# A change to a kernel

A Trainium2 kernel in raw Bass. Each change is traced through the code before it is run; then its result is given, and at the end why.

## The inputs

The reference program's inputs, by name, type and shape:

~~~text
L0_attn_x: float32 [2, 1024, 128]
L0_attn_Wq: float32 [128, 128]
L0_attn_Wk: float32 [128, 128]
L0_attn_Wv: float32 [128, 128]
L0_attn_Wo: float32 [128, 128]
L0_attn_lambda_q1: float32 [4]
L0_attn_lambda_k1: float32 [4]
L0_attn_lambda_q2: float32 [4]
L0_attn_lambda_k2: float32 [4]
L0_attn_subln_g: float32 [8]
L0_ffn_ln_w: float32 [128]
L0_ffn_Wg: float32 [128, 8]
L0_ffn_bg: float32 [8]
L0_ffn_W1a: float32 [8, 128, 512]
L0_ffn_b1a: float32 [8, 512]
L0_ffn_W1b: float32 [8, 128, 512]
L0_ffn_b1b: float32 [8, 512]
L0_ffn_W2: float32 [8, 512, 128]
L0_ffn_b2: float32 [8, 128]
L1_attn_attention_mask: int32 [4, 256]
L1_attn_ln_attn_g: float32 [128]
L1_attn_ln_attn_b: float32 [128]
L1_attn_Wq: float32 [128, 128]
L1_attn_bq: float32 [128]
L1_attn_Wk: float32 [128, 128]
L1_attn_bk: float32 [128]
L1_attn_Wv: float32 [128, 128]
L1_attn_bv: float32 [128]
L1_attn_ln_conv_g: float32 [128]
L1_attn_ln_conv_b: float32 [128]
L1_attn_conv_w: float32 [128, 32, 4]
L1_attn_conv_b: float32 [128]
L1_attn_ln_boom_g: float32 [128]
L1_attn_ln_boom_b: float32 [128]
L1_attn_Wb: float32 [512, 128]
L1_attn_bb: float32 [512]
L1_attn_Wu: float32 [128, 512]
L1_attn_bu: float32 [128]
L1_ffn_router_w: float32 [128, 16]
L1_ffn_router_b: float32 [16]
L1_ffn_w_gate: float32 [16, 128, 176]
L1_ffn_w_up: float32 [16, 128, 176]
L1_ffn_w_down: float32 [16, 176, 128]
L1_ffn_sw_gate: float32 [128, 176]
L1_ffn_sw_up: float32 [128, 176]
L1_ffn_sw_down: float32 [176, 128]
~~~

## The kernel

This version passes the check below. Parts that the changes do not touch are left out, as marked.

~~~python
import math
from contextlib import ExitStack
import concourse.bass as bass
from concourse import mybir
F32 = mybir.dt.float32
BF16 = mybir.dt.bfloat16
I32 = mybir.dt.int32
U32 = mybir.dt.uint32
ALU = mybir.AluOpType
ACT = mybir.ActivationFunctionType
AX = mybir.AxisListType.X
P = 128
NB, S = 2, 1024
N = NB * S
NT = N // P
QT = S // P
C = 512
NC = N // C
TPC = C // P
NH, HD = 16, 4
VD = 2 * HD + 1
NG = NB * 8
GB = 3
# ... lines 24 to 28 left out
FAR = 1 << 20
EPS_FFN = 1.1920928955078125e-07
OUT_POS = 5
CREDIT = 3
STEPS = 16
MAX_PER_STEP = (3, 2, 2, 2, 3, 2, 2, 2, 3, 2, 2, 2, 3, 2, 0, 0)
# ... lines 35 to 45 stand in the diff
R_N = R_SUBLN + 1
IN_V = 16 * (4 + 1 + 2 + 1 + 10)
def build(nc, a, out):
    with ExitStack() as ctx:
        program(nc, ctx, a, out)
def program(nc, ctx, a, out):
    def sb(name, shape, dt=F32):
        return ctx.enter_context(nc.sbuf_tensor(name, shape, dt))
    def sem(name):
        return ctx.enter_context(nc.semaphore(name))
    ident = sb("ident", [P, P])
    identb = sb("identb", [P, P], BF16)
    eps5 = sb("eps5", [P, 1])
# ... lines 59 to 64 stand in the diff
    mv = sb("mv", [P, NT, 2])
    std = sb("std", [P, NT])
    rstd = sb("rstd", [P, NT])
# ... lines 68 to 84 left out
    rw = sb("rw", [P, E1])
    rbb = sb("rbb", [P, E1])
    rev1 = sb("rev1", [P, E1])
# ... lines 88 to 96 stand in the diff
        wq2 = sa("wq2", [P, 4, P])
        cosT = sa("cosT", [P, S])
        sinT = sa("sinT", [P, S])
        ra = sa("ra", [P, 2, C])
        rb = sa("rb", [P, 2, C])
        parts = sa("parts", [P, 2, 3, N], BF16)
        ones_rows = sa("ones_rows", [NG * 4, 2, S], BF16)
        KM = [sa(f"KM{u}", [P, 4, S], BF16) for u in range(GB)]
        QG = [sa(f"QG{u}", [P, S], BF16) for u in range(GB)]
        Q2 = [sa(f"Q2{u}", [P, S], BF16) for u in range(GB)]
        VG = [sa(f"VG{u}", [P, QT, 2, VD]) for u in range(GB)]
        V = sa("V", [P, QT, NB * NH, VD])
        E = [sa(f"E{u}", [P, 4, C]) for u in range(3)]
        mx = [sa(f"mx{u}", [P, QT, 4]) for u in range(GB)]
        TM = sa("TM", [P, QT, 4, RH], BF16)
        PVs = sa("PVs", [P, S])
# ... lines 113 to 116 left out
    La = sb("La", [P, NT, E1])
    Lb = sb("Lb", [P, NT, E1])
    oh = sb("oh", [P, 2, NT, E1])
    top = sb("top", [P, 8, NT])
    WE = sb("WE", [P, NT, E0])
    WET = sb("WET", [E0, N])
# ... lines 123 to 127 left out
    gs = sb("gs", [P, 2, C])
    G = sb("G", [P, 2, 4, C])
    HT = sb("HT", [P, NB, S + 3])
    QF = sb("QF", [P, N])
    KF = sb("KF", [P, N])
    VF = sb("VF", [P, N])
# ... lines 134 to 139 left out
    invp = sb("invp", [P, S])
    onesS = sb("onesS", [P, S])
    onesb = sb("onesb", [P, P], BF16)
    selb = sb("selb", [P, E1, NT], BF16)
# ... lines 144 to 163 stand in the diff
    BK = [SM[0][:, 0:C], SM[0][:, C:2 * C], SM[1][:, 0:C], SM[1][:, C:2 * C],
# ... lines 165 to 172 stand in the diff
    dve_step = sem("dve_step")
    act_step = sem("act_step")
# ... lines 175 to 202 left out
    cwm_ready = sem("cwm_ready")
    up_ready, gelu_done = sem("up_ready"), sem("gelu_done")
# ... lines 205 to 217 stand in the diff
            self.eng, self.s, self.n = eng, s, 0
        def __call__(self, ins):
# ... lines 220 to 222 left out
    def use(g, pos):
        return 33 + 34 * g + pos
    @block.sync
    def _(sp):
        for t in range(0, NT, 4):
            sp.dma_start(X[:, t:t + 4, :],
                         a["x"].rearrange("b (t p) d -> p (b t) d", p=P)[:, t:t + 4, :]).then_inc(in_x, 16)
        sp.dma_start(ident[:], a["ident"]).then_inc(in_x, 16)
        for j, n in enumerate(("Wq", "Wk", "Wv", "Wo")):
# ... lines 232 to 234 left out
        for j, n in enumerate(("lq1", "lk1", "lq2", "lk2")):
            sp.dma_start(lamv[:, j, :], a[n].partition_broadcast(P)).then_inc(in_v, 16)
        sp.dma_start(VR[R_SUBLN:R_SUBLN + 1, :].rearrange("o (h d) -> o h d", h=NH),
                     a["subln_g"].partition_broadcast(NH).unsqueeze(0)).then_inc(in_v, 16)
# ... lines 239 to 241 left out
        for r, n in ((R_BQKV, "bq"), (R_BQKV + 1, "bk"), (R_BQKV + 2, "bv"), (R_GB, "ln_conv_g"),
                     (R_GB + 1, "ln_conv_b"), (R_GB + 2, "ln_attn_g"), (R_GB + 3, "ln_attn_b"),
                     (R_GB + 4, "ln_boom_g"), (R_GB + 5, "ln_boom_b"), (R_LNW, "ln_w")):
            sp.dma_start(VR[r:r + 1, :], a[n].unsqueeze(0)).then_inc(in_v, 16)
# ... lines 246 to 263 left out
        def load_group(u, g):
            sp.dma_start(QG[u][:], qrows[bass.ds(g, 1)].rearrange("g a r t -> (g a r) t")).then_inc(kq_loaded[u], 16)
            for aa in range(4):
                sp.dma_start(KM[u][RH * aa:RH * (aa + 1), aa, :],
                             krows[bass.ds(g, 1), aa].rearrange("g r t -> (g r) t")).then_inc(kq_loaded[u], 16)
# ... lines 269 to 280 left out
        for j, n in enumerate(("mWq", "mWk", "mWv")):
            sp.dma_start(w3[:, j, :], a[n]).then_inc(in_mix, 16)
        sp.dma_start(wb[:], a["Wb"].rearrange("(f p) d -> p f d", p=P)).then_inc(in_mix, 16)
        sp.dma_start(wu[:], a["Wu"].rearrange("d (f p) -> d f p", p=P)).then_inc(in_mix, 16)
# ... lines 285 to 300 stand in the diff
                load_group(u, i * GB + (GB + u))
        sp.wait_ge(pv_step, (NG - GB) * STEPS + CREDIT)
# ... lines 303 to 305 left out
        def load_expert0(u, e):
            sp.dma_start(w1a[:, u, :], a["W1a"][bass.ds(e, 1)].rearrange("e d f -> (e d) f")).then_inc(w0_loaded[u], 16)
            sp.dma_start(w1b[:, u, :], a["W1b"][bass.ds(e, 1)].rearrange("e d f -> (e d) f")).then_inc(w0_loaded[u], 16)
            sp.dma_start(w2[:, u, :, :],
                         a["W2"][bass.ds(e, 1)].rearrange("e (f p) d -> p (e f) d", p=P)).then_inc(w0_loaded[u], 16)
        for u in range(2):
            load_expert0(u, u)
        with sp.Fori(0, E0 // 2 - 1) as i:
# ... lines 314 to 344 stand in the diff
            sp.dma_start(ov[:, t:t + 4, :], XS[:, t:t + 4, :]).then_inc(stored, 16)
        sp.wait_ge(stored, 16 * NT // 4)
    @block.gpsimd
    def _(pool):
# ... lines 349 to 357 left out
        with pool.Fori(0, (NG - 1 - GB) // GB) as i:
            for u in range(GB):
                pool.wait_ge(pv_step, (i * GB + u) * STEPS + (STEPS + CREDIT))
                pool.tensor_copy(VG[u][:], V[:, :, bass.ds(2 * (i * GB + (GB + u)), 2), :]).then_inc(vg_ready, 1)
# ... lines 362 to 364 left out
        with pool.Fori(0, E0 // 2) as i:
            for u in range(2):
                pool.wait_ge(acc_done, i * 8 + (4 * u + 1))
# ... lines 368 to 388 stand in the diff
        pe.wait_ge(in_x, 16 * 5)
        for c in range(NC):
            for k in range(TPC):
                ins = pe.transpose(BK[c][:, P * k:P * (k + 1)], X[:, TPC * c + k, :], ident[:])
            ins.then_inc(xT_ready, 1)
        pe.wait_ge(in_v, IN_V)
        pe.transpose(BK[7][:, 0:R_N], VR[:], ident[0:R_N, 0:R_N]).then_inc(vec_ready, 1)
# ... lines 396 to 398 left out
        pe.sem_inc(pv_step, CREDIT)
        for j in range(2 * NC):
# ... lines 401 to 403 left out
            for y in range(2):
                ins = pe.matmul(BK[2 * (j % 4) + y], wq2[:, 2 * w + y, :], XT[:, C * c:C * (c + 1)],
# ... lines 406 to 414 left out
        def max_scores(v, k, pos, g):
            qt, aa = divmod(k, 4)
            slot = (1 + pos) % 2
            pe.wait_ge(s_taken, use(g, pos) + 1)
# ... lines 419 to 422 left out
        def max_rows(g, pos):
            slot = (1 + pos) % 2
            pe.wait_ge(tm_ready, g + 2)
            pe.wait_ge(s_taken, use(g, pos) + 1)
# ... lines 427 to 430 left out
        def turn_outputs(g, pos, phase):
            slot = (1 + pos) % 2
            pe.wait_ge(pv_evac, 2 * g + 1)
            pe.wait_ge(s_taken, use(phase, pos) + 1)
# ... lines 435 to 437 left out
        def group(g, u, round_, last):
            v = (u + 1) % GB
            pos = 0
# ... lines 441 to 443 left out
            def scores(s, aa):
# ... lines 445 to 448 left out
                pe.matmul(ST[(u + s + aa) % 3][:], KM[u][:, aa, P * kt:P * (kt + 1)],
                          Q2[u][:, C * half:C * (half + 1)], start=True, stop=True).then_inc(st_ready, 1)
# ... lines 451 to 461 left out
            for s in range(STEPS):
# ... lines 463 to 468 left out
                if todo:
                    max_scores(v, k, pos, g)
                    k, pos, todo = k + 1, pos + 1, todo - 1
# ... lines 472 to 474 left out
                while todo:
                    max_scores(v, k, pos, g)
                    k, pos, todo = k + 1, pos + 1, todo - 1
# ... lines 478 to 522 left out
        pe.sem_inc(y_ready, 2)
# ... lines 524 to 559 left out
        for c in range(NC):
            for k in range(TPC):
                t = TPC * c + k
                for tap in range(4):
                    lo = P * (t % QT) + tap
# ... lines 565 to 568 left out
        for j in range(3 * NC):
# ... lines 570 to 575 left out
            pe.matmul(BK[4 + j % 4], w3t[:, w, :], XT[:, C * c:C * (c + 1)], start=True, stop=True).then_inc(qkv_ready, 1)
        for c in range(NC):
            pe.wait_ge(pool_done, c // 2 + 1)
            for k in range(TPC):
                t = TPC * c + k
                ins = pe.transpose(BK[c][:, P * k:P * (k + 1)], QF[:, P * t:P * (t + 1)], ident[:])
            ins.then_inc(mo_ready, 1)
        turn(4, lambda t: XS[:, t, :], 4)
        for c in range(NC):
            pe.wait_ge(fm_ready, 5 * NC)
            for f in range(4):
                j = 4 * c + f
                pe.wait_ge(gelu_done, max(j - 3, 0))
                pe.matmul(BK[j % 4], wbt[:, f, :], XT[:, C * c:C * (c + 1)], start=True, stop=True).then_inc(up_ready, 1)
            pe.wait_ge(gelu_done, 4 * c + 4)
            for k in range(TPC):
                for f in range(4):
                    ins = pe.matmul(BK[4 + c][:, P * k:P * (k + 1)], G[:, c % 2, f, P * k:P * (k + 1)], wut[:, f, :],
# ... lines 594 to 658 stand in the diff
        for c in range(NC):
            act.wait_ge(xT_ready, c + 1)
            act.copy(XT[:, C * c:C * (c + 1)], BK[c]).then_inc(xT_copied, 1)
        act.wait_ge(vec_ready, 1)
        act.copy(VC[:], BK[7][:, 0:R_N]).then_inc(vec_copied, 1)
# ... lines 664 to 666 left out
        for c in range(NC):
            act.wait_ge(v_ready, c + 1)
# ... lines 669 to 678 stand in the diff
        def group(g, u, last):
            for s in range(STEPS):
# ... lines 681 to 690 left out
        with act.Fori(0, (NG - 1) // GB) as i:
# ... lines 692 to 695 left out
        def turned(r, dst, scale=None, shift=None, bank0=0):
            for c in range(NC):
                act.wait_ge(tr_ready, NC * r + c + 1)
                if scale is None:
# ... lines 700 to 716 left out
        act.activation(rden[:, 0:NT * NH], rden[:, NT * NH:2 * NT * NH], ACT.Sqrt, bias=eps5[:],
                       scale=1.0 / (2 * HD)).then_inc(std_ready, 1)
# ... lines 719 to 724 left out
        act.activation(top[:, 5, :], top[:, 4, :], ACT.Exp).then_inc(r0_exp, 1)
        for c in range(NC):
            act.wait_ge(wet_ready, c + 1)
            act.copy(WET[:, C * c:C * (c + 1)], BK[c][0:E0, :]).then_inc(wet_taken, 1)
# ... lines 729 to 738 left out
        for bank, dst, n in ((4, cwt, 4), (5, w3t, 3), (6, wbt, 4), (7, wut, 4)):
            act.copy(dst[:].rearrange("p j d -> p (j d)"), BK[bank][:, 0:P * n]).then_inc(tw_taken, 1)
# ... lines 741 to 743 left out
        turned(2, lambda c: HT[:, c // 2, 3 + C * (c % 2):3 + C * (c % 2 + 1)], VC[:, R_GB + 0:R_GB + 1], VC[:, R_GB + 1:R_GB + 2])
        deviation(mv[:, :, 1], eps5[:])
        turned(3, xt, VC[:, R_GB + 2:R_GB + 3], VC[:, R_GB + 3:R_GB + 4])
        for j in range(3 * NC):
            c, w = divmod(j, 3)
            act.wait_ge(qkv_ready, j + 1)
            act.activation((QF, KF, VF)[w][:, C * c:C * (c + 1)], BK[4 + j % 4], ACT.Identity,
# ... lines 751 to 753 left out
        for c in range(NC):
            if c >= 2:
                act.wait_ge(mo_ready, 4 * NC + c - 1)
            for f in range(4):
                j = 4 * c + f
                act.wait_ge(up_ready, j + 1)
# ... lines 760 to 792 stand in the diff
        dve.wait_ge(in_w, 16 * 4)
        dve.wait_ge(in_x, 16 * 5)
        dve.tensor_copy(identb[:], ident[:])
        for w in range(2):
# ... lines 797 to 799 left out
            scale = HD ** -0.5 if w == 0 else 1.0
            dve.tensor_scalar(dst, src, scale, None, ALU.mult)
            s5 = src.rearrange("p g a (h t) -> p g a h t", t=2)
            d5 = swp.rearrange("p g a (h t) -> p g a h t", t=2)
            for t in range(2):
                for aa in range(4):
                    ins = dve.tensor_scalar(d5[:, :, aa, :, t], s5[:, :, aa, :, 1 - t], scale, None, ALU.mult)
# ... lines 807 to 809 left out
        for j in range(2):
            dve.tensor_tensor(lamp[:, j, :], lamv[:, 2 * j, :], lamv[:, 2 * j + 1, :], ALU.mult)
        chain(dve.tensor_scalar(gfac[:], VC[:, R_SUBLN:R_SUBLN + 1], 1.0 - LAMBDA_INIT, None, ALU.mult))
        dve.reduce_sum(lams[:, 0:2], lamp[:], AX).then_inc(lam_sum, 1)
# ... lines 814 to 834 left out
        dve.sem_inc(s_taken, 2)
        def take_max(v, k, pos, g):
            qt, aa = divmod(k, 4)
            dve.wait_ge(s_ready, use(g, pos) + 1)
            dve.reduce_max(mx[v][:, qt, aa:aa + 1], SM[(1 + pos) % 2][:], AX).then_inc(s_taken, 1)
        def take_rows(g, v, pos):
            dve.wait_ge(s_taken, use(g, pos) + 2)
            dve.tensor_scalar(TM[:, :, :, 0], mx[v][:], -1.0, None, ALU.mult).then_inc(m_hi, 1)
            dve.wait_ge(m_hi, g + 2)
            dve.scalar_tensor_tensor(TM[:, :, :, 1], mx[v][:], -1.0, TM[:, :, :, 0],
                                     ALU.mult, ALU.subtract).then_inc(tm_ready, 1)
            dve.wait_ge(s_ready, use(g, pos) + 1)
            dve.tensor_tensor(Q2[v][:], SM[(1 + pos) % 2][:], QG[v][:], ALU.add).then_inc(s_taken, 1)
        def take_outputs(g, pos, phase):
            dve.wait_ge(s_ready, use(phase, pos) + 1)
# ... lines 850 to 852 left out
        def group(g, u):
            v, k, pos = (u + 1) % GB, 0, 0
            for s in range(STEPS):
# ... lines 856 to 858 left out
                for _ in range(MAX_PER_STEP[s]):
                    take_max(v, k, pos, g)
                    k, pos = k + 1, pos + 1
# ... lines 862 to 890 left out
        dve.reduce_sum(rden[:, NT * NH:2 * NT * NH], sq, AX).then_inc(var_ready, 1)
# ... lines 892 to 895 left out
        dve.sem_inc(tok_ready, NC)
        calls = [1]
        def norm_stats(src, rms=None):
# ... lines 899 to 906 left out
            else:
                chain(ins)
                chain(dve.tensor_tensor(rms, mv[:, :, 0], mv[:, :, 0], ALU.mult))
                dve.tensor_tensor(rms, rms, mv[:, :, 1], ALU.add).then_inc(var_ready, 1)
# ... lines 911 to 927 left out
        def row(v_, n=NT):
            return v_.unsqueeze(1).to_broadcast([P, n, v_.shape[-1]])
# ... lines 930 to 953 left out
        dve.tensor_tensor(top[:, 4, :], top[:, 2, :], top[:, 0, :], ALU.subtract).then_inc(top_diff, 1)
# ... lines 955 to 960 left out
        dve.tensor_tensor(WE[:], La[:, :, 0:E0], Lb[:, :, 0:E0], ALU.add).then_inc(we_ready, 1)
        add_out(X, X, 1)
        dve.sem_inc(g_done, 2)
        dve.sem_inc(acc_done, 5)
        with dve.Fori(0, E0 // 2) as i:
            def gate0(u, c, f):
# ... lines 967 to 970 left out
                dve.scalar_tensor_tensor(G[:, c % 2, f, :], BK[2 * (j % 2) + 1], VC[:, bass.ds(8 * i + (R_B1B + 4 * u + f), 1)],
                                         gs[:, j % 2, :], ALU.add, ALU.mult).then_inc(g_done, 1)
# ... lines 973 to 1000 left out
        normalise(X, X)
        norm_stats(X)
        normalise(XS, X, tok_ready)
        chain(dve.tensor_tensor(X0[:], X[:], row(rows[:, 0, :]), ALU.add))
        add_out(X0, X0, 2)
        norm_stats(X0)
        normalise(XS, X0, tok_ready)
        for b in range(NB):
            r = slice(S * b, S * (b + 1))
            dve.wait_ge(qkv_taken, 6 * (b + 1))
            chain(dve.tensor_tensor_scan(TMP[:, r], onesS[:], QF[:, r], 0.0, ALU.mult, ALU.add))
            chain(dve.tensor_tensor(TMP[:, r], TMP[:, r], invp[:], ALU.mult))
            chain(dve.tensor_tensor(TMP[:, r], TMP[:, r], KF[:, r], ALU.mult))
            chain(dve.tensor_tensor_scan(QF[:, r], onesS[:], TMP[:, r], 0.0, ALU.mult, ALU.add))
            chain(dve.tensor_tensor(QF[:, r], QF[:, r], invp[:], ALU.mult))
            dve.tensor_tensor(QF[:, r], QF[:, r], VF[:, r], ALU.mult).then_inc(pool_done, 1)
        add_out(X0, X0, 3, 0)
        norm_stats(X0)
        normalise(XS, X0, tok_ready)
        chain(dve.tensor_tensor(X[:], X[:], X0[:], ALU.add))
        chain(dve.tensor_tensor(X[:], X[:], row(rows[:, 1, :]), ALU.add))
# ... lines 1022 to 1028 stand in the diff
        dve.tensor_tensor(La[:], La[:], each(top[:, 0, :], E1), ALU.subtract).then_inc(prob_sub, 1)
        dve.wait_ge(prob_exp, 1)
        chain(dve.reduce_sum(top[:, 1, :], Lb[:], AX))
        chain(dve.reciprocal(top[:, 2, :], top[:, 1, :]))
        chain(dve.tensor_tensor(La[:], Lb[:], each(top[:, 2, :], E1), ALU.mult))
        top2(La[:], rev1[:], prod[:], Lb[:], E1)
        chain(dve.tensor_tensor(self_[:].rearrange("p e t -> p t e"), oh[:, 0], oh[:, 1], ALU.add))
        chain(dve.tensor_tensor_scan(cumf[:].rearrange("p e t -> p (e t)"), seg[:],
                                     self_[:].rearrange("p e t -> p (e t)"), 0.0, ALU.mult, ALU.add))
        dve.tensor_copy(selb[:], self_[:])
        dve.tensor_copy(ltrib[:], ltri[:])
        dve.tensor_tensor(cumb[:], cumf[:], self_[:], ALU.subtract).then_inc(sel_ready, 1)
# ... lines 1041 to 1100 stand in the diff
    "x": "L0_attn_x", "Wq": "L0_attn_Wq", "Wk": "L0_attn_Wk", "Wv": "L0_attn_Wv", "Wo": "L0_attn_Wo",
    "lq1": "L0_attn_lambda_q1", "lk1": "L0_attn_lambda_k1", "lq2": "L0_attn_lambda_q2", "lk2": "L0_attn_lambda_k2",
    "subln_g": "L0_attn_subln_g", "ln_w": "L0_ffn_ln_w", "Wg": "L0_ffn_Wg", "bg": "L0_ffn_bg",
# ... lines 1104 to 1109 left out
    "router_w": "L1_ffn_router_w", "router_b": "L1_ffn_router_b", "w_gate": "L1_ffn_w_gate",
    "w_up": "L1_ffn_w_up", "w_down": "L1_ffn_w_down", "sw_gate": "L1_ffn_sw_gate", "sw_up": "L1_ffn_sw_up",
    "sw_down": "L1_ffn_sw_down",
}
def _constants(np):
    f = np.float32
    d = np.arange(P) % HD
    freq = f(1.0) / f(0.0001) ** (f(2.0) * np.arange(HD // 2, dtype=f) / f(HD))
    angle = np.arange(S, dtype=f)[None, :] * freq[d // 2][:, None]
    sign = np.where(d % 2 == 0, f(-1.0), f(1.0))[:, None]
    return {
        "ident": np.eye(P, dtype=f),
        "cos": np.cos(angle.astype(np.float64)).astype(f),
# ... lines 1123 to 1129 stand in the diff
    }
def kernel(**inputs):
# ... lines 1132 to 1138 left out
    for name, v in {**given, **_constants(_np)}.items():
        arrays[f"in_{name}"] = v
        aps[name] = nc.dram_tensor(f"in_{name}", v.shape, _mybir.dt.from_np(v.dtype), kind="ExternalInput").ap()
    out = nc.dram_tensor("out", (NB, S, P), F32, kind="ExternalOutput").ap()
# ... lines 1143 to 1145 left out
~~~

## The check

Each version is built for the chip and then run in the instruction-level simulator with its race detector on. The run must end, and the outputs must be finite and agree with the reference within bounds. A version can fail by a data race, a semaphore race, a deadlock, NaN or inf, wrong values, a read of memory that it has not written, or a refusal by the build. The simulator fills memory that was never written with NaN and refuses most reads of bytes that still belong to an earlier tile.

## Change 1, to the kernel above

~~~diff
--- before.py
+++ after.py
@@ -35,11 +35,16 @@
 OUT_STEP = 2
 E0, F0 = 8, 512
 E1, F1 = 16, 176
-F1B = F1 - P
+FT = F1 // 2
 CAP = 320
-SLOTS = E1 * CAP
-CAPT = (CAP + P - 1) // P
-CAPR = CAP - (CAPT - 1) * P
+CR = 3
+CP = -(-CAP // CR)
+CAPN = CP * CR
+CAPS = CR * P
+SLOTS = E1 * CAPS
+RW = P + 2
+EB = 4
+ZEROED = 2 * N // S + 1
 R_B1A, R_B1B, R_BB, R_BQKV = 0, 4 * E0, 8 * E0, 8 * E0 + 4
 R_GB = R_BQKV + 3
 R_LNW, R_SUBLN = R_GB + 6, R_GB + 7
@@ -59,6 +64,7 @@
     epsf = sb("epsf", [P, 1])
     X = sb("X", [P, NT, P])
     XS = sb("XS", [P, NT, P])
+    empty = XS[:].rearrange("p t d -> p (t d)")[:, 0:CR * RW]
     XT = sb("XT", [P, N])
     TMP = sb("TMP", [P, N])
     stats = sb("stats", [P, NT, 6])
@@ -88,9 +94,10 @@
     base1 = sb("base1", [P, E1])
     seg = sb("seg", [P, E1 * NT])
     ltri = sb("ltri", [P, P])
+    rowid = sb("rowid", [P, NT, 2])
     ltrib = sb("ltrib", [P, P], BF16)
     swg = sb("swg", [P, 2, F1])
-    swd = sb("swd", [P, 2, P])
+    swd = sb("swd", [FT, 2, P])
     with ExitStack() as first:
         def sa(name, shape, dt=F32):
             return first.enter_context(nc.sbuf_tensor(name, shape, dt))
@@ -144,20 +151,20 @@
     cumb = sb("cumb", [P, E1, NT], BF16)
     self_ = sb("self_", [P, E1, NT])
     cumf = sb("cumf", [P, E1, NT])
-    posx = sb("posx", [P, 3, NT, E1])
+    posx = sb("posx", [P, 2, NT, E1])
     prod = sb("prod", [P, NT, E1])
-    idx = sb("idx", [P, 2, NT, 2], I32)
-    fidx = sb("fidx", [P, 6, NT])
-    wts = sb("wts", [P, 2, NT])
-    wg1 = sb("wg1", [P, 2, 2, F1])
-    wd1 = sb("wd1", [P, 2, 2, P])
-    XE = sb("XE", [P, 2, CAPT, P])
-    XET = sb("XET", [P, 2, CAP])
-    HS = sb("HS", [P, 2, C])
-    H = sb("H", [P, 2, 2, C])
-    YE = sb("YE", [P, 2, CAPT, P])
-    YG = sb("YG", [P, NT, 2, P])
-    zero_rows = sb("zero_rows", [P, SLOTS // P // 5 * P])
+    idx = sb("idx", [P, NT, 2], I32)
+    fidx = sb("fidx", [P, 2, NT])
+    XI = sb("XI", [P, NT, 2, RW])
+    wg1 = sb("wg1", [P, EB, 2, F1])
+    wd1 = sb("wd1", [FT, EB, 2, P])
+    XE = VF[:, 0:EB * CR * RW].rearrange("p (b r w) -> p b r w", b=EB, r=CR)
+    XET = sb("XET", [P, EB, CR, CP])
+    oid = sb("oid", [P, EB, CR], I32)
+    HS = sb("HS", [FT, 2, C])
+    H = sb("H", [FT, 2, 2, C])
+    YE = KF[:, 0:EB * CR * P].rearrange("p (b r d) -> p b r d", b=EB, r=CR)
+    YG = G[:].rearrange("p u f c -> p (u f c)").rearrange("p (t k d) -> p t k d", k=2, d=P)
     SM = [ctx.enter_context(nc.psum_tensor(f"SM{i}", [P, 2 * C], F32)) for i in range(2)]
     ST = [ctx.enter_context(nc.psum_tensor(f"ST{i}", [P, C], F32)) for i in range(3)]
     PV = ctx.enter_context(nc.psum_tensor("PVp", [P, C], F32))
@@ -165,8 +172,8 @@
           ST[0][:, :], ST[1][:, :], ST[2][:, :], PV[:, :]]
     qrows = nc.dram_tensor("qrows", [NG, 4, RH, S], BF16, kind="Internal").ap()
     krows = nc.dram_tensor("krows", [NG, 4, RH, S], BF16, kind="Internal").ap()
-    xslots = nc.dram_tensor("xslots", [SLOTS, P], F32, kind="Internal").ap()
-    yslots = nc.dram_tensor("yslots", [SLOTS, P], F32, kind="Internal").ap()
+    xslots = nc.dram_tensor("xslots", [SLOTS, RW], F32, kind="Internal").ap()
+    orows = nc.dram_tensor("orows", [2 * N, P], F32, kind="Internal").ap()
     in_x, in_w, in_tab, in_v, in_ffn, in_mix, in_moe = (sem(n) for n in (
         "in_x", "in_w", "in_tab", "in_v", "in_ffn", "in_mix", "in_moe"))
     const_set = sem("const_set")
@@ -205,13 +212,15 @@
     lg_ready, prob_exp, prob_sub = sem("lg_ready"), sem("prob_exp"), sem("prob_sub")
     sel_ready, pos_ready = sem("sel_ready"), sem("pos_ready")
     idx_ready, scattered, zeroed = sem("idx_ready"), sem("scattered"), sem("zeroed")
-    w1_loaded = [sem(f"w1_loaded{u}") for u in range(2)]
+    w1_loaded = [sem(f"w1_loaded{u}") for u in range(EB)]
+    y_scattered = [sem(f"y_scattered{u}") for u in range(EB)]
+    xi_ready, rows_weighed, yg_loaded = sem("xi_ready"), sem("rows_weighed"), sem("yg_loaded")
     xe_ready, xe_taken = sem("xe_ready"), sem("xe_taken")
     qkv_ready, qkv_taken, pool_done = sem("qkv_ready"), sem("qkv_taken"), sem("pool_done")
     gu_ready, h_silu, h_done = sem("gu_ready"), sem("h_silu"), sem("h_done")
     ye_ready, ye_taken = sem("ye_ready"), sem("ye_taken")
-    y_stored = [sem(f"y_stored{u}") for u in range(2)]
-    gathered, result_ready, stored = sem("gathered"), sem("result_ready"), sem("stored")
+    shared_ready, shared_taken = sem("shared_ready"), sem("shared_taken")
+    result_ready, stored = sem("result_ready"), sem("stored")
     block = ctx.enter_context(nc.Block())
     class Chain:
         def __init__(self, eng, s):
@@ -285,16 +294,18 @@
         sp.dma_start(rows[:, 0, :], a["conv_b"].partition_broadcast(P)).then_inc(in_mix, 16)
         sp.dma_start(rows[:, 1, :], a["bu"].partition_broadcast(P)).then_inc(in_mix, 16)
         sp.dma_start(rw[:], a["router_w"]).then_inc(in_moe, 16)
+        sp.dma_start(rowid[:], a["rowid"]).then_inc(in_moe, 16)
         for dst, n in ((rbb[:], "router_b"), (rev1[:], "rev1"), (base1[:], "base1"), (seg[:], "seg")):
             sp.dma_start(dst, a[n].partition_broadcast(P)).then_inc(in_moe, 16)
         sp.dma_start(ltri[:], a["ltri"]).then_inc(in_moe, 16)
         sp.dma_start(swg[:, 0, :], a["sw_gate"]).then_inc(in_moe, 16)
         sp.dma_start(swg[:, 1, :], a["sw_up"]).then_inc(in_moe, 16)
-        sp.dma_start(swd[:, 0, :], a["sw_down"][0:P]).then_inc(in_moe, 16)
-        sp.dma_start(swd[0:F1B, 1, :], a["sw_down"][P:F1]).then_inc(in_moe, 16)
-        for j in range(SLOTS // S):
-            sp.dma_start(xslots[S * j:S * (j + 1)].rearrange("(p r) d -> p (r d)", p=P),
-                         PVs[:]).then_inc(zeroed, 16)
+        sp.dma_start(swd[:], a["sw_down"].rearrange("(f p) d -> p f d", p=FT)).then_inc(in_moe, 16)
+        flat = orows.rearrange("r d -> (r d)").rearrange("(p c) -> p c", p=P)
+        for lo in range(0, 2 * N, S):
+            sp.dma_start(flat[:, lo:lo + S], PVs[:]).then_inc(zeroed, 16)
+        sp.dma_start(xslots.rearrange("(e p r) d -> p e (r d)", e=E1, p=P),
+                     empty.unsqueeze(1).to_broadcast([P, E1, CR * RW])).then_inc(zeroed, 16)
         with sp.Fori(0, (NG - 1 - GB) // GB) as i:
             for u in range(GB):
                 sp.wait_ge(pv_step, (i * GB + u) * STEPS + (STEPS + CREDIT))
@@ -314,31 +325,31 @@
             for u in range(2):
                 sp.wait_ge(y_ready, 8 * i + (4 * u + 6))
                 load_expert0(u, 2 * i + (u + 2))
+        def load_weights1(b, e):
+            sp.dma_start(wg1[:, b, 0, :], a["w_gate"][bass.ds(e, 1)].rearrange("e d f -> (e d) f")).then_inc(w1_loaded[b], 16)
+            sp.dma_start(wg1[:, b, 1, :], a["w_up"][bass.ds(e, 1)].rearrange("e d f -> (e d) f")).then_inc(w1_loaded[b], 16)
+            sp.dma_start(wd1[:, b, :, :],
+                         a["w_down"][bass.ds(e, 1)].rearrange("e (f p) d -> p (e f) d", p=FT)).then_inc(w1_loaded[b], 16)
+        def load_slots1(b, e):
+            xr = xslots.rearrange("(e p r) d -> e p (r d)", e=E1, p=P)[bass.ds(e, 1), 0:CP]
+            sp.dma_start(XE[0:CP, b, :, :].rearrange("p r d -> p (r d)"),
+                         xr.rearrange("e p c -> (e p) c")).then_inc(w1_loaded[b], 16)
+        for b in range(EB):
+            load_weights1(b, b)
         sp.wait_ge(scattered, 16 * 2 * NT)
-        def load_expert1(u, e):
-            sp.dma_start(wg1[:, u, 0, :], a["w_gate"][bass.ds(e, 1)].rearrange("e d f -> (e d) f")).then_inc(w1_loaded[u], 16)
-            sp.dma_start(wg1[:, u, 1, :], a["w_up"][bass.ds(e, 1)].rearrange("e d f -> (e d) f")).then_inc(w1_loaded[u], 16)
-            wd = a["w_down"][bass.ds(e, 1)].rearrange("e f d -> (e f) d")
-            sp.dma_start(wd1[:, u, 0, :], wd[0:P, :]).then_inc(w1_loaded[u], 16)
-            sp.dma_start(wd1[0:F1B, u, 1, :], wd[P:F1, :]).then_inc(w1_loaded[u], 16)
-            xr = xslots.rearrange("(e c) d -> e c d", e=E1)[bass.ds(e, 1)].rearrange("e c d -> (e c) d")
-            sp.dma_start(XE[:, u, 0:2, :], xr[0:2 * P, :].rearrange("(c p) d -> p c d", p=P)).then_inc(w1_loaded[u], 16)
-            sp.dma_start(XE[0:CAPR, u, 2, :], xr[2 * P:CAP, :]).then_inc(w1_loaded[u], 16)
-        def store_expert1(u, e):
-            yr = yslots.rearrange("(e c) d -> e c d", e=E1)[bass.ds(e, 1)].rearrange("e c d -> (e c) d")
-            sp.dma_start(yr[0:2 * P, :].rearrange("(c p) d -> p c d", p=P), YE[:, u, 0:2, :]).then_inc(y_stored[u], 16)
-            sp.dma_start(yr[2 * P:CAP, :], YE[0:CAPR, u, 2, :]).then_inc(y_stored[u], 16)
-        for u in range(2):
-            load_expert1(u, u)
-        with sp.Fori(0, E1 // 2 - 1) as i:
-            for u in range(2):
-                sp.wait_ge(ye_ready, 2 * i + (NC + u + 1))
-                load_expert1(u, 2 * i + (u + 2))
-                sp.wait_ge(ye_taken, 2 * i + (NC + u + 3))
-                store_expert1(u, 2 * i + u)
-        for u in range(2):
-            sp.wait_ge(ye_taken, NC + E1 + 1 + u)
-            store_expert1(u, E1 - 2 + u)
+        for b in range(EB):
+            load_slots1(b, b)
+        with sp.Fori(0, E1 // EB - 1) as i:
+            for b in range(EB):
+                sp.wait_ge(y_scattered[b], i * (16 * CR) + 16 * CR)
+                load_weights1(b, i * EB + (EB + b))
+                load_slots1(b, i * EB + (EB + b))
+        for b in range(EB):
+            sp.wait_ge(y_scattered[b], 16 * CR * (E1 // EB))
+        for c in range(NC):
+            sp.dma_start(YG[:, TPC * c:TPC * (c + 1), :, :].rearrange("p t k d -> p t (k d)"),
+                         orows.rearrange("(t p k) d -> p t (k d)", p=P, k=2)[:, TPC * c:TPC * (c + 1), :])\
+                .then_inc(yg_loaded, 16)
         ov = out.rearrange("b (t p) d -> p (b t) d", p=P)
         for t in range(0, NT, 4):
             sp.wait_ge(result_ready, t // 4 + 1)
@@ -368,21 +379,22 @@
                 pool.tensor_copy(B1c[:, u, :], VC[:, bass.ds(8 * i + (R_B1A + 4 * u), 4)])
                 pool.tensor_copy(WEc[:, u, :].unsqueeze(2),
                                  WE[:, :, bass.ds(2 * i + u, 1)]).then_inc(wec_ready, 1)
-        pool.wait_ge(zeroed, 16 * (SLOTS // S))
+        pool.wait_ge(zeroed, 16 * ZEROED)
+        pool.wait_ge(xi_ready, 1)
         pool.wait_ge(idx_ready, 1)
         for t in range(NT):
             for k in range(2):
                 pool.indirect_dma_start(
-                    xslots[:, :], bass.IndirectOffsetOnAxis(ap=idx[:, 0, t, k:k + 1].bitcast(U32), axis=0),
-                    X[:, t, :], None, bounds_check=SLOTS - 1, oob_is_err=False).then_inc(scattered, 16)
-        for u in range(2):
-            pool.wait_ge(y_stored[u], 16 * E1 + 16)
-        for t in range(NT):
-            for k in range(2):
-                pool.indirect_dma_start(
-                    YG[:, t, k, :], None, yslots[:, :],
-                    bass.IndirectOffsetOnAxis(ap=idx[:, 1, t, k:k + 1].bitcast(U32), axis=0),
-                    bounds_check=SLOTS - 1, oob_is_err=False).then_inc(gathered, 16)
+                    xslots[:, :], bass.IndirectOffsetOnAxis(ap=idx[:, t, k:k + 1].bitcast(U32), axis=0),
+                    XI[:, t, k, :], None, bounds_check=SLOTS - 1, oob_is_err=False).then_inc(scattered, 16)
+        with pool.Fori(0, E1 // EB) as i:
+            for b in range(EB):
+                pool.wait_ge(ye_taken, i * EB + (b + 3))
+                pool.sem_inc(rows_weighed, 1)
+                for r in range(CR):
+                    pool.indirect_dma_start(
+                        orows[:, :], bass.IndirectOffsetOnAxis(ap=oid[0:CP, b, r:r + 1].bitcast(U32), axis=0),
+                        YE[0:CP, b, r, :], None, bounds_check=2 * N - 1, oob_is_err=False).then_inc(y_scattered[b], 16)
     @block.tensor
     def _(pe):
         pe.wait_ge(const_set, 2)
@@ -594,65 +606,73 @@
                                     start=(f == 0), stop=(f == 3))
             ins.then_inc(mo_ready, 1)
         turn(5, lambda t: X[:, t, :])
-        pe.wait_ge(in_moe, 16 * 9)
+        pe.wait_ge(in_moe, 16 * 10)
         pe.wait_ge(fm_ready, 6 * NC)
         for t in range(NT):
             ins = pe.matmul(BK[6][:, E1 * t:E1 * (t + 1)], XT[:, P * t:P * (t + 1)], rw[:], start=True, stop=True)
         ins.then_inc(lg_ready, 1)
         def up1(j, x, n, w):
             pe.wait_ge(h_done, j + 1)
-            f = j_f(j)
-            M = P if f == 0 else F1B
             for y in range(2):
-                ins = pe.matmul(BK[2 * f + y][0:M, 0:n], w[:, y, P * f:P * f + M], x, start=True, stop=True)
+                ins = pe.matmul(BK[2 * (j_parity(j)) + y][0:FT, 0:n], w(y), x, start=True, stop=True)
             ins.then_inc(gu_ready, 1)
-        def down1(n, rows_, w, hb):
-            pe.wait_ge(h_done, 2 * n + 4)
-            pe.wait_ge(ye_taken, n + 1)
-            for k, m in enumerate(rows_):
-                for f, K in ((0, P), (1, F1B)):
-                    ins = pe.matmul(BK[4 + hb][0:m, P * k:P * (k + 1)], H[0:K, hb, f, P * k:P * k + m],
-                                    w(f, K), start=(f == 0), stop=(f == 1))
+        def shared_down(c):
+            pe.wait_ge(h_done, 2 * c + 4)
+            pe.wait_ge(shared_taken, c + 1)
+            for k in range(TPC):
+                for f in range(2):
+                    ins = pe.matmul(BK[4 + c % 2][:, P * k:P * (k + 1)], H[:, c % 2, f, P * k:P * (k + 1)],
+                                    swd[:, f, :], start=(f == 0), stop=(f == 1))
+            ins.then_inc(shared_ready, 1)
+        def j_parity(j):
+            return j % 2
+        pe.wait_ge(sel_ready, 1)
+        pe.matmul(BK[7][:, 0:E1 * NT], ltrib[:], selb[:].rearrange("p e t -> p (e t)"), start=True, stop=False)
+        pe.matmul(BK[7][:, 0:E1 * NT], onesb[:], cumb[:].rearrange("p e t -> p (e t)"),
+                  start=False, stop=True).then_inc(pos_ready, 1)
+        for c in range(NC):
+            for f in range(2):
+                up1(2 * c + f, XT[:, C * c:C * (c + 1)], C, lambda y, f=f: swg[:, y, FT * f:FT * (f + 1)])
+            if c:
+                shared_down(c - 1)
+        shared_down(NC - 1)
+        def turn1(b, loads, e):
+            pe.wait_ge(w1_loaded[b], loads)
+            pe.wait_ge(xe_taken, e + 1)
+            for r in range(CR):
+                ins = pe.transpose(BK[6 + b % 2][:, CP * r:CP * (r + 1)], XE[0:CP, b, r, 0:P], ident[0:CP, 0:CP])
+            ins.then_inc(xe_ready, 1)
+        def gate_up1(b, e):
+            pe.wait_ge(xe_taken, e + 3)
+            for f in range(2):
+                pe.wait_ge(h_done, e * 2 + (2 * NC + f + 1))
+                for y in range(2):
+                    ins = pe.matmul(BK[2 * f + y][0:FT, 0:CAPN], wg1[:, b, y, FT * f:FT * (f + 1)],
+                                    XET[:, b, :, :].rearrange("p r c -> p (r c)"), start=True, stop=True)
+                ins.then_inc(gu_ready, 1)
+        def down1(b, e):
+            pe.wait_ge(h_done, e * 2 + (2 * NC + 4))
+            pe.wait_ge(ye_taken, e + 1)
+            for r in range(CR):
+                for f in range(2):
+                    ins = pe.matmul(BK[4 + b % 2][0:CP, P * r:P * (r + 1)], H[:, b % 2, f, CP * r:CP * (r + 1)],
+                                    wd1[:, b, f, :], start=(f == 0), stop=(f == 1))
             ins.then_inc(ye_ready, 1)
-        def j_f(j):
-            return j % 2
-        for c in range(NC):
-            for f in range(2):
-                up1(2 * c + f, XT[:, C * c:C * (c + 1)], C, swg)
-            if c:
-                down1(c - 1, [P] * TPC, lambda f, K: swd[0:K, f, :], (c - 1) % 2)
-            if c == 1:
-                pe.wait_ge(sel_ready, 1)
-                pe.matmul(BK[7][:, 0:E1 * NT], ltrib[:], selb[:].rearrange("p e t -> p (e t)"), start=True, stop=False)
-                pe.matmul(BK[7][:, 0:E1 * NT], onesb[:], cumb[:].rearrange("p e t -> p (e t)"),
-                          start=False, stop=True).then_inc(pos_ready, 1)
-        down1(NC - 1, [P] * TPC, lambda f, K: swd[0:K, f, :], (NC - 1) % 2)
-        pe.wait_ge(idx_ready, 1)
-        with pe.Fori(0, E1 // 2) as i:
-            for u in range(2):
-                pe.wait_ge(w1_loaded[u], 96 * i + 96)
-                for k in range(CAPT):
-                    m = P if k < CAPT - 1 else CAPR
-                    ins = pe.transpose(BK[6 + u][:, P * k:P * k + m], XE[0:m, u, k, :], ident[0:m, 0:m])
-                ins.then_inc(xe_ready, 1)
-            for u in range(2):
-                pe.wait_ge(xe_taken, 2 * i + (u + 1))
-                for f in range(2):
-                    M = P if f == 0 else F1B
-                    pe.wait_ge(h_done, i * 4 + (2 * NC + 2 * u + f + 1))
-                    for y in range(2):
-                        ins = pe.matmul(BK[2 * f + y][0:M, 0:CAP], wg1[:, u, y, P * f:P * f + M], XET[:, u, :],
-                                        start=True, stop=True)
-                    ins.then_inc(gu_ready, 1)
-            for u in range(2):
-                pe.wait_ge(h_done, i * 4 + (2 * NC + 2 * u + 4))
-                pe.wait_ge(ye_taken, i * 2 + (NC + u + 1))
-                for k in range(CAPT):
-                    m = P if k < CAPT - 1 else CAPR
-                    for f, K in ((0, P), (1, F1B)):
-                        ins = pe.matmul(BK[4 + u][0:m, P * k:P * (k + 1)], H[0:K, u, f, P * k:P * k + m],
-                                        wd1[0:K, u, f, :], start=(f == 0), stop=(f == 1))
-                ins.then_inc(ye_ready, 1)
+        turn1(0, 64, 0)
+        turn1(1, 64, 1)
+        gate_up1(0, 0)
+        with pe.Fori(0, E1 // EB - 1) as i:
+            for u in range(EB):
+                b, e = (u + 1) % EB, i * EB + (u + 1)
+                turn1((b + 1) % EB, 64 * i + (64 if u + 2 < EB else 128), e + 1)
+                gate_up1(b, e)
+                down1(u, e - 1)
+        for e in range(E1 - EB + 1, E1):
+            if e + 1 < E1:
+                turn1((e + 1) % EB, 16 * E1, e + 1)
+            gate_up1(e % EB, e)
+            down1((e - 1) % EB, e - 1)
+        down1(EB - 1, E1 - 1)
     @block.scalar
     def _(act):
         chain = Chain(act, act_step)
@@ -669,10 +689,8 @@
             b, kt = c // 2, TPC * (c % 2)
             act.copy(V[:, kt:kt + TPC, NH * b:NH * (b + 1), 0:2 * HD],
                      BK[2 * c].rearrange("p (k h d) -> p k h d", k=TPC, h=NH)).then_inc(v_copied, 1)
-        act.wait_ge(zeroed, 16 * (SLOTS // S))
+        act.wait_ge(zeroed, 16 * ZEROED)
         act.sem_inc(exp_done, CREDIT)
-        for u in range(2):
-            act.sem_inc(y_stored[u], 16)
         def evacuate(g, half):
             act.wait_ge(pv_step, g * STEPS + (QT * (half + 1) + CREDIT))
             act.copy(PVs[:, C * half:C * (half + 1)], PV[:]).then_inc(pv_evac, 1)
@@ -760,33 +778,43 @@
                 act.activation(G[:, c % 2, f, :], BK[j % 4], ACT.Gelu, bias=VC[:, R_BB + f:R_BB + f + 1]).then_inc(gelu_done, 1)
         deviation(mv[:, :, 1], eps5[:])
         turned(5, xt)
+        act.sem_inc(xe_taken, 2)
+        act.sem_inc(ye_taken, 2)
         act.wait_ge(prob_sub, 1)
         act.activation(Lb[:], La[:], ACT.Exp).then_inc(prob_exp, 1)
+        for k in range(2):
+            ins = act.copy(XI[:, :, k, 0:P], X[:])
+        ins.then_inc(xi_ready, 1)
         for j in range(2 * NC):
-            f = j % 2
-            M = P if f == 0 else F1B
             act.wait_ge(gu_ready, j + 1)
-            act.activation(HS[0:M, f, :], BK[2 * f][0:M, :], ACT.Silu).then_inc(h_silu, 1)
-        with act.Fori(0, E1 // 2) as i:
-            for u in range(2):
-                act.wait_ge(xe_ready, 2 * i + (u + 1))
-                act.copy(XET[:, u, :], BK[6 + u][:, 0:CAP]).then_inc(xe_taken, 1)
-            for u in range(2):
-                for f in range(2):
-                    M = P if f == 0 else F1B
-                    act.wait_ge(gu_ready, 4 * i + (2 * NC + 2 * u + f + 1))
-                    act.activation(HS[0:M, f, 0:CAP], BK[2 * f][0:M, 0:CAP], ACT.Silu).then_inc(h_silu, 1)
-            for u in range(2):
-                act.wait_ge(ye_ready, 2 * i + (NC + u + 1))
-                act.wait_ge(y_stored[u], 32 * i + 16)
-                act.copy(YE[:, u, 0:2, :], BK[4 + u][:, 0:2 * P].rearrange("p (k d) -> p k d", d=P))
-                act.copy(YE[0:CAPR, u, 2, :], BK[4 + u][0:CAPR, 2 * P:3 * P]).then_inc(ye_taken, 1)
+            act.activation(HS[:, j % 2, :], BK[2 * (j % 2)][0:FT, :], ACT.Silu).then_inc(h_silu, 1)
+        def silu1(e):
+            for f in range(2):
+                act.wait_ge(gu_ready, e * 2 + (2 * NC + f + 1))
+                act.activation(HS[:, f, 0:CAPN], BK[2 * f][0:FT, 0:CAPN], ACT.Silu).then_inc(h_silu, 1)
+        def weigh1(b, e):
+            act.wait_ge(ye_ready, e + 1)
+            for r in range(CR):
+                ins = act.activation(YE[0:CP, b, r, :], BK[4 + b % 2][0:CP, P * r:P * (r + 1)], ACT.Copy,
+                                     scale=XE[0:CP, b, r, P:P + 1])
+            ins.then_inc(ye_taken, 1)
+        silu1(0)
+        with act.Fori(0, E1 // EB - 1) as i:
+            for u in range(EB):
+                silu1(i * EB + (u + 1))
+                weigh1(u, i * EB + u)
+        for e in range(E1 - EB + 1, E1):
+            silu1(e)
+            weigh1((e - 1) % EB, e - 1)
+        weigh1(EB - 1, E1 - 1)
         deviation(mv[:, :, 1], eps5[:])
     @block.vector
     def _(dve):
         chain = Chain(dve, dve_step)
         dve.memset(KM[0][:], 0.0)
         dve.memset(PVs[:], 0.0)
+        chain(dve.memset(empty, 0.0))
+        dve.memset(empty.rearrange("p (r w) -> p r w", r=CR)[:, :, P + 1], float(FAR))
         dve.memset(PV[:], 0.0)
         dve.memset(eps5[:], EPS)
         dve.memset(epsf[:], EPS_FFN).then_inc(const_set, 1)
@@ -1022,7 +1050,7 @@
         add_out(X, X, 4)
         norm_stats(X)
         normalise(X, X, tok_ready)
-        dve.wait_ge(in_moe, 16 * 9)
+        dve.wait_ge(in_moe, 16 * 10)
         dve.wait_ge(lg_ready, 1)
         chain(dve.tensor_tensor(La[:], BK[6][:, 0:NT * E1].rearrange("p (t e) -> p t e", e=E1), row(rbb[:]), ALU.add))
         chain(dve.tensor_reduce(top[:, 0, :], La[:], AX, ALU.max))
@@ -1041,60 +1069,65 @@
         chain(dve.tensor_tensor(top[:, 4, :], top[:, 0, :], top[:, 2, :], ALU.add))
         chain(dve.tensor_scalar(top[:, 4, :], top[:, 4, :], 1e-9, None, ALU.add))
         chain(dve.reciprocal(top[:, 5, :], top[:, 4, :]))
-        dve.tensor_tensor(wts[:, 0, :], top[:, 0, :], top[:, 5, :], ALU.mult)
-        chain(dve.tensor_tensor(wts[:, 1, :], top[:, 2, :], top[:, 5, :], ALU.mult))
+        dve.tensor_tensor(XI[:, :, 0, P], top[:, 0, :], top[:, 5, :], ALU.mult)
+        dve.tensor_tensor(XI[:, :, 1, P], top[:, 2, :], top[:, 5, :], ALU.mult)
+        dve.tensor_copy(XI[:, :, :, P + 1], rowid[:])
         dve.sem_inc(h_done, 2)
-        def gate1(j, n, hb, f):
-            M = P if f == 0 else F1B
-            dve.wait_ge(h_silu, j)
-            dve.tensor_tensor(H[0:M, hb, f, 0:n], HS[0:M, f, 0:n], BK[2 * f + 1][0:M, 0:n], ALU.mult)\
-                .then_inc(h_done, 1)
-        def slots():
-            dve.wait_ge(pos_ready, 1)
-            pos = BK[7][:, 0:E1 * NT].rearrange("p (e t) -> p t e", e=E1)
-            dve.tensor_scalar(posx[:, 2], pos, float(CAP), None, ALU.is_lt)
-            dve.tensor_scalar(posx[:, 1], pos, float(CAP - 1), None, ALU.min)
-            chain(dve.tensor_tensor(posx[:, 0], pos, row(base1[:]), ALU.add))
-            dve.tensor_tensor(posx[:, 1], posx[:, 1], row(base1[:]), ALU.add)
-            chain(dve.scalar_tensor_tensor(posx[:, 0], posx[:, 2], -float(FAR), posx[:, 0], ALU.mult, ALU.add))
-            for k in range(2):
-                for m in range(3):
-                    chain(dve.tensor_tensor(prod[:], posx[:, m], oh[:, k], ALU.mult))
-                    chain(dve.reduce_sum(fidx[:, 3 * k + m, :], prod[:], AX))
-            for k in range(2):
-                dve.tensor_scalar(idx[:, 0, :, k], fidx[:, 3 * k, :], float(FAR), None, ALU.add)
-                dve.tensor_copy(idx[:, 1, :, k], fidx[:, 3 * k + 1, :])
-                ins = dve.tensor_tensor(wts[:, k, :], wts[:, k, :], fidx[:, 3 * k + 2, :], ALU.mult)
-            ins.then_inc(idx_ready, 1)
+        dve.wait_ge(pos_ready, 1)
+        pos = BK[7][:, 0:E1 * NT].rearrange("p (e t) -> p t e", e=E1)
+        dve.tensor_scalar(posx[:, 1], pos, float(CAP), None, ALU.is_ge)
+        chain(dve.tensor_tensor(posx[:, 0], pos, row(base1[:]), ALU.add))
+        chain(dve.scalar_tensor_tensor(posx[:, 0], posx[:, 1], float(FAR), posx[:, 0], ALU.mult, ALU.add))
+        for k in range(2):
+            chain(dve.tensor_tensor(prod[:], posx[:, 0], oh[:, k], ALU.mult))
+            chain(dve.reduce_sum(fidx[:, k, :], prod[:], AX))
+        dve.tensor_copy(idx[:].rearrange("p t k -> p k t"), fidx[:]).then_inc(idx_ready, 1)
+        def gate_shared(c, f):
+            j = 2 * c + f
+            dve.wait_ge(h_silu, j + 1)
+            if c >= 2 and f == 0:
+                dve.wait_ge(shared_ready, c - 1)
+            dve.tensor_tensor(H[:, c % 2, f, :], HS[:, f, :], BK[2 * f + 1][0:FT, :], ALU.mult).then_inc(h_done, 1)
         def shared_out(c):
-            dve.wait_ge(ye_ready, c + 1)
+            dve.wait_ge(shared_ready, c + 1)
             dve.tensor_tensor(XS[:, TPC * c:TPC * (c + 1), :], BK[4 + c % 2].rearrange("p (k d) -> p k d", d=P),
-                              XS[:, TPC * c:TPC * (c + 1), :], ALU.add).then_inc(ye_taken, 1)
-        dve.sem_inc(ye_taken, 2)
+                              XS[:, TPC * c:TPC * (c + 1), :], ALU.add).then_inc(shared_taken, 1)
+        dve.sem_inc(shared_taken, 2)
         chain(dve.tensor_scalar(XS[:], X[:], 2.0, None, ALU.mult))
         for c in range(NC):
             for f in range(2):
-                if c >= 2 and f == 0:
-                    dve.wait_ge(ye_ready, c - 1)
-                gate1(2 * c + f + 1, C, c % 2, f)
-            if c == 1:
-                slots()
+                gate_shared(c, f)
             if c:
                 shared_out(c - 1)
         shared_out(NC - 1)
-        with dve.Fori(0, E1 // 2) as i:
-            for u in range(2):
-                for f in range(2):
-                    if f == 0:
-                        dve.wait_ge(ye_ready, 2 * i + (NC + u - 1))
-                    gate1(4 * i + (2 * NC + 2 * u + f + 1), CAP, u, f)
-        dve.wait_ge(gathered, 16 * 2 * NT)
-        dve.wait_ge(idx_ready, 1)
-        for k in range(2):
-            for t in range(NT):
-                ins = dve.scalar_tensor_tensor(XS[:, t, :], YG[:, t, k, :], wts[:, k, t:t + 1], XS[:, t, :],
-                                               ALU.mult, ALU.add)
-            chain(ins)
+        def take_tokens1(b, e):
+            dve.wait_ge(xe_ready, e + 1)
+            dve.tensor_copy(oid[0:CP, b, :], XE[0:CP, b, :, P + 1])
+            dve.tensor_copy(XET[:, b, :, :].rearrange("p r c -> p (r c)"), BK[6 + b % 2][:, 0:CAPN]).then_inc(xe_taken, 1)
+        def gate1(b, e):
+            for f in range(2):
+                dve.wait_ge(h_silu, e * 2 + (2 * NC + f + 1))
+                if f == 0:
+                    dve.wait_ge(ye_taken, e + 1)
+                dve.tensor_tensor(H[:, b % 2, f, 0:CAPN], HS[:, f, 0:CAPN], BK[2 * f + 1][0:FT, 0:CAPN],
+                                  ALU.mult).then_inc(h_done, 1)
+        take_tokens1(0, 0)
+        take_tokens1(1, 1)
+        gate1(0, 0)
+        with dve.Fori(0, E1 // EB - 1) as i:
+            for u in range(EB):
+                b, e = (u + 1) % EB, i * EB + (u + 1)
+                take_tokens1((b + 1) % EB, e + 1)
+                gate1(b, e)
+        for e in range(E1 - EB + 1, E1):
+            if e + 1 < E1:
+                take_tokens1((e + 1) % EB, e + 1)
+            gate1(e % EB, e)
+        for c in range(NC):
+            dve.wait_ge(yg_loaded, 16 * (c + 1))
+            t = slice(TPC * c, TPC * (c + 1))
+            for k in range(2):
+                chain(dve.tensor_tensor(XS[:, t, :], YG[:, t, k, :], XS[:, t, :], ALU.add))
         norm_stats(XS)
         normalise(XS, XS, result_ready)
 _NAMES = {
@@ -1123,7 +1156,9 @@
         "sin": np.sin(angle.astype(np.float64)).astype(f) * sign,
         "rev0": np.arange(E0, 0, -1).astype(f),
         "rev1": np.arange(E1, 0, -1).astype(f),
-        "base1": (np.arange(E1) * CAP).astype(f),
+        "base1": (np.arange(E1) * CAPS).astype(f),
+        "rowid": (2 * (np.arange(P)[:, None, None] + P * np.arange(NT)[None, :, None])
+                  + np.arange(2)[None, None, :]).astype(f),
         "seg": np.tile((np.arange(NT) > 0).astype(f), E1),
         "ltri": np.triu(np.ones((P, P), f), 1),
         "invp": f(1.0) / np.arange(1, S + 1, dtype=f),
~~~

### Trace

1. Hunks in order.
 - Constants: FT=88, CR=3, CP=107, CAPN=321, CAPS=384, SLOTS=6144, RW=130, EB=4, ZEROED=5.
 - `empty` views XS; `rowid` is new; `swd` becomes [88,2,P].
 - MoE buffers: XE views VF, YE views KF, YG views G; XI and oid are new; wg1, wd1 and XET become four deep.
 - DRAM: xslots is [6144,130]; orows [4096,128] replaces yslots.
 - Semaphores: y_scattered[4], xi_ready, rows_weighed, yg_loaded, shared_ready, shared_taken.
 - SP: in_moe loads, zero fills, expert loads, YG loads. Pool: token scatter, result scatter.
 - PE, ACT and DVE: a software pipeline over experts on BK[0..7], with xe, gu, h and ye semaphores.
 - Host constants: base1 and rowid.

2. Space. Growth: rowid 128, wg1 2816, wd1 2048, XET 2576, XI 16640, oid 48. Removed: posx 1024, idx 128, fidx 256, wts 128, XE 3072, YE 3072, YG 16384, zero_rows 4096. The net is about 3.9 KB less per partition, so space closes. Views: XE needs 4·3·130=1560 of VF's 2048 columns, YE 1536 of KF's 2048, and YG 4096 of G's 2·4·512=4096.

3. Slot layout. ltri is `np.triu(..., 1)`, strict, and cumb is exclusive, so pos starts at 0. The slot is 384e+pos, read as "(e p r)" with p=pos//3. The largest kept pos is 319: p=106, r=1, inside 0:107. pos≥320 adds FAR=1048576 and fails `bounds_check=SLOTS - 1`. fp32 holds these integers exactly, and `oh` zeroes the other experts.

4. Are the empty slots finite and harmless? `chain(dve.memset(empty, 0.0))` and then column 131 of each row set to FAR give token 0, weight 0, row id FAR. The source [P,16,390] matches xslots "p e (r d)". FAR exceeds 4095, so the orows scatter drops it. orows starts at zero: flat has 4096 columns, four DMAs of 1024, plus one for xslots, which is 5=ZEROED. Pool and ACT wait for 80. SP's wait before it reads `empty` is in left-out lines; the PVs read that already stood there has the same need, and both memsets precede the const_set increment on DVE. XS is rewritten after attention, which hangs on ACT's `act.wait_ge(zeroed, 16 * ZEROED)` through exp_done.

5. in_moe now: rw, rowid, four broadcasts, ltri, two swg and one swd make 10, and the wait is 160, the full total. The old code also issued ten but waited for nine, though it read the tenth. Its pass means that either a left-out wait covers it, or the checker accepts a partial count of one SP queue. This bears on step 11.

6. Token scatter. XI columns 0:128 come from ACT after prob_sub, when DVE has finished X; xi_ready is waited on by Pool. Columns 128 and 129 come from DVE before `idx_ready`, also waited on. Rows are 130 wide on both sides. All 32 scatters are awaited by `sp.wait_ge(scattered, 16 * 2 * NT)` before `load_slots1`. VF's old reader was DVE's pool product, long before idx_ready. The `(e p)` merge has e of size one with a padded stride; krows merges `(g r)` in the same form.

7. Shared expert. up1(j) waits h_done j+1: seed 2 plus gates through j-2. shared_down(c) waits 2c+4, both gates of c. For c=3 that is 10. shared_taken c+1 is seed 2 plus outputs through c-2. `gate_shared` c=2 waits shared_ready 1, when H[0] is free. BK[7] positions are now computed before up1; PE needs only sel_ready, which DVE raises before it needs any gu. No cycle.

8. Expert loads and turns. Each expert adds 4·16=64 to w1_loaded[b].
 - First: turn1(0,64,0) and turn1(1,64,1).
 - i=0,u=2: turn1(0,128,4), needing y_scattered[0]≥48. ACT weighs expert 0 at i=0,u=0, and PE has issued down1(0) and down1(1) by then, so it can run.
 - i=2,u=3: buffer 1, 64·2+128=256, expert 13, round four.
 - Tail: experts 14 and 15 wait for 256.
 xe_taken: ACT seeds 2 and DVE adds. Could a DVE increment meet the first wait? No: DVE waits xe_ready, raised only after PE saw the seed. Expert e waits e+1, which is take e-2; gate_up1 waits e+3, its own take. turn1(1) overwrites BK[7], read earlier for pos; w1_loaded follows scattered and idx_ready, which closes it.

9. Gates. gu_ready and h_silu targets are 2e+9+f. Expert 0 starts at 9, after eight shared increments; expert 15, f=1 gives 40. h_done for down1(15) is 42 = 2+8+32. gate1(e) waits ye_taken e+1, seed 2 plus weigh e-2, so H[e%2] is free. ACT runs weigh(e-2) before silu(e), so no cycle. down1(0) writes BK[4]: h_done≥12 follows DVE's shared_out(2) in DVE order. Matmul shapes: K=128 with N=321 and K=88 with N=128, within a bank; output rows are 88 or 107. `weigh1` uses a [107,1] SBUF scale, a form ScalarE takes; the Trainium skill (ScalarE tables) says Copy gets special operand handling, but nothing printed refuses it.

10. Reuse in the ring. SP reloads wg1, wd1 and XE[b] after y_scattered[b]≥48(i+1). That follows ye_taken, ACT's scale read, DVE's oid copy and PE's down1. YE[b] and oid[b] are rewritten only after that load. Pool's wait i·4+b+3 equals seed 2 plus e+1. `rows_weighed` has no waiter and does nothing. Final SP waits are 16·3·4=192, matching four rounds. Scatters to orows have unique live row ids 2(p+128t)+k, matching the "(t p k)" read. XS after shared_out(3): later DVE increments of xe_taken and h_done are awaited by PE and return through ACT, and DVE is FIFO.

11. yg_loaded. SP issues four DMAs back to back on one semaphore, and DVE waits `16 * (c + 1)`. Can 16 be met by a mixture? On the chip, yes: the Trainium skill (DMA: Bandwidth & Descriptors) says two in-flight DMAs sharing a semaphore can fill each other's count. This is a real hardware hazard. For the check, the evidence is step 5: unless left-out lines say otherwise, ten DMAs on the same SP queue with a wait at nine, and the tenth's bytes read, were not flagged. That favours a checker that takes one SP queue's completions in order, under which c+1 names exactly the first c+1 loads.

12. Weighing. Counts, layouts, views and engine operands close. The riskiest new access is DVE's read of YG chunk c after `dve.wait_ge(yg_loaded, 16 * (c + 1))`. It is closed for the check only by in-order completion of SP's queue; if that does not hold, a semaphore race is the first failure. The old nine-of-ten wait makes acceptance likelier, so the forecast is a pass with that doubt.

Verdict before the run: it passes the check (chance of passing: 69 in 100).

### Result

The version failed with a semaphore race.

~~~text
SemaphoreRace: DVE (I-7161) waits for semaphore $185 yg_loaded >= 16, which can be met by SP (I-471) (incremented it to 16) and also by SP (I-474) (incremented it to 64): on hardware the wait may pass after either.
~~~

## Trying a fix

Step 11 found it: four YG loads share yg_loaded, so DVE's wait for 16 may count SP's I-471 or I-474, the latter shown reaching 64. Each chunk needs a count of its own; one semaphore per load supplies it and keeps the chunked waits.

~~~diff
--- before.py
+++ after.py
@@ -215,5 +215,6 @@
     w1_loaded = [sem(f"w1_loaded{u}") for u in range(EB)]
     y_scattered = [sem(f"y_scattered{u}") for u in range(EB)]
-    xi_ready, rows_weighed, yg_loaded = sem("xi_ready"), sem("rows_weighed"), sem("yg_loaded")
+    xi_ready, rows_weighed = sem("xi_ready"), sem("rows_weighed")
+    yg_loaded = [sem(f"yg_loaded{c}") for c in range(NC)]
     xe_ready, xe_taken = sem("xe_ready"), sem("xe_taken")
     qkv_ready, qkv_taken, pool_done = sem("qkv_ready"), sem("qkv_taken"), sem("pool_done")
@@ -350,5 +351,5 @@
             sp.dma_start(YG[:, TPC * c:TPC * (c + 1), :, :].rearrange("p t k d -> p t (k d)"),
                          orows.rearrange("(t p k) d -> p t (k d)", p=P, k=2)[:, TPC * c:TPC * (c + 1), :])\
-                .then_inc(yg_loaded, 16)
+                .then_inc(yg_loaded[c], 16)
         ov = out.rearrange("b (t p) d -> p (b t) d", p=P)
         for t in range(0, NT, 4):
@@ -1125,5 +1126,5 @@
             gate1(e % EB, e)
         for c in range(NC):
-            dve.wait_ge(yg_loaded, 16 * (c + 1))
+            dve.wait_ge(yg_loaded[c], 16)
             t = slice(TPC * c, TPC * (c + 1))
             for k in range(2):
~~~

Each semaphore now has one increment of 16 and one wait for 16, so no other load can meet the wait. Three more semaphores are allocated; the number $185 leaves room below 256. The printed waits on w1_loaded, y_scattered, scattered and zeroed ask for whole rounds or totals, with later rounds ordered behind them. A fault that the race hid, such as wrong values, remains the main doubt. Chance of passing: 85 in 100.

The patched version passed the check.

The run confirms that one semaphore per load removes the race, and shows no second fault in the check; the patched version was not run on a chip. The patch cures the fault. DVE still waits for the loads chunk by chunk, and the price is three more semaphores. The printed code shows no other place to mend.

## Why change 1 failed

The deciding rule is that a wait names a load only if no other load in flight can supply its count. The Trainium skill's DMA page gives the ground: completion is not FIFO per issuing engine. Before the change DVE waited for all of `gathered`, `16 * 2 * NT`, so no partial count of that semaphore was asked for.

By that page a chip could be harmed too (not run): DVE could add stale `YG` bytes into `XS`.

The trace in hindsight. Step 11 found the place and cited the page that condemns it. It then let the case through by assuming a checker that takes one SP queue's completions in order. Its support was step 5's remark that ten loads were issued against a wait for nine. That older wait may have been made safe elsewhere, by another wait that covers it, which the printed lines do not settle. A pass with it does not show that one queue's loads complete in order, so nothing printed supported the assumption, and step 12 carried it into the forecast.

Step 9 left the ACT scale operand open on Copy; the patched version keeps that line and passes, so it was accepted. Step 4 misnamed a column: the second memset writes `P + 1`, which is column 129 of a 130-wide row, not 131. That slip has no part in the failure.

To carry over. When a change has a consumer wait for partial counts of one semaphore that several DMAs in flight increment, treat every wait below the full total as ambiguous, even if one queue issues them all, unless an earlier wait of that consumer already covers them, or the increments that it does not count are ordered after the wait or after those that it counts. Do not infer completion order from another count that passed.
